# A change to a kernel

A Trainium2 kernel in raw Bass. Each change is traced through the code before it is run; then its result is given, and at the end why.

## The inputs

From the reference program:

~~~python
kernel_name = 'mk_seq_postln_d1_jaxref_r4_0c7530'
_drawn_inputs = setup_inputs
def setup_inputs(seed: int=0):
    np.random.seed(seed)
    _w = jnp.asarray
    def _L0_attn_setup():
        import jax, jax.numpy as jnp
        import numpy as np
        B, T, D = (1, 1024, 256)
        H, KD, VD = (16, 64, 64)
        MIN_THETA, MAX_THETA = (1.0, 10000.0)
        def _sin_cos(t, d, dtype):
            half = d // 2
            p = jnp.arange(half, dtype=dtype) / (half - 1)
            thetas = MIN_THETA * (MAX_THETA / MIN_THETA) ** p
            pos = jnp.arange(t, dtype=dtype)[:, None] / thetas[None, :]
            return (jnp.sin(pos), jnp.cos(pos))
        def _rope(x, sin, cos):
            d = x.shape[-1] // 2
            x_hi, x_lo = (x[..., :d], x[..., d:])
            y_lo = x_lo * cos + x_hi * sin
            y_hi = x_hi * cos - x_lo * sin
            return jnp.concatenate([y_lo, y_hi], axis=-1)
        key = jax.random.key(seed)
        k0, k1, k2 = jax.random.split(key, 3)
        x = jax.random.normal(k0, (B, T, D), dtype=jnp.float32)
        W_in = jax.random.normal(k1, ((2 * KD + VD) * H, D), dtype=jnp.float32) * 0.02
        b_in = jnp.zeros(((2 * KD + VD) * H,), dtype=jnp.float32)
        W_out = jax.random.normal(k2, (D, H * VD), dtype=jnp.float32) * 0.02
        b_out = jnp.zeros((D,), dtype=jnp.float32)
        return {'x': x, 'W_in': W_in, 'b_in': b_in, 'W_out': W_out, 'b_out': b_out}
    _L0_attn_in = _L0_attn_setup()
    def _L0_ffn_setup():
        import jax, jax.numpy as jnp
        import numpy as np
        N_EXPERTS = 16
        TOP_K = int(N_EXPERTS * 0.2)
        EPS = 1e-12
        key = jax.random.key(seed)
        ks = jax.random.split(key, 6)
        B, T, D, H, E = (4, 256, 256, 512, N_EXPERTS)
        x = jax.random.normal(ks[0], (B, T, D), dtype=jnp.float32)
        gate = jax.random.normal(ks[1], (D, E), dtype=jnp.float32)
        W1 = jax.random.normal(ks[2], (E, D, H), dtype=jnp.float32) * (1.0 / np.sqrt(D))
        b1 = jax.random.normal(ks[3], (E, H), dtype=jnp.float32) * 0.02
        W2 = jax.random.normal(ks[4], (E, H, D), dtype=jnp.float32) * (1.0 / np.sqrt(H))
        b2 = jax.random.normal(ks[5], (E, D), dtype=jnp.float32) * 0.02
        return {'x': x, 'gate': gate, 'W1': W1, 'b1': b1, 'W2': W2, 'b2': b2}
    _L0_ffn_in = _L0_ffn_setup()
    _d = {'L0_attn_x': _L0_attn_in['x'], 'L0_attn_W_in': _L0_attn_in['W_in'], 'L0_attn_b_in': _L0_attn_in['b_in'], 'L0_attn_W_out': _L0_attn_in['W_out'], 'L0_attn_b_out': _L0_attn_in['b_out'], 'L0_ffn_gate': _L0_ffn_in['gate'], 'L0_ffn_W1': _L0_ffn_in['W1'], 'L0_ffn_b1': _L0_ffn_in['b1'], 'L0_ffn_W2': _L0_ffn_in['W2'], 'L0_ffn_b2': _L0_ffn_in['b2']}
    _x0 = _d['L0_attn_x']
    _d['L0_attn_x'] = jax.random.normal(jax.random.fold_in(jax.random.key(seed), 1), (4, 1024, 256), dtype=_x0.dtype)
    del _x0
    return _d
def setup_inputs(seed=0):
    import zlib
    import numpy as np
    out = dict(_drawn_inputs(seed))
    spreads = {'L0_attn_b_in': (0.0, 0.1), 'L0_attn_b_out': (0.0, 0.1)}
    factors = {'L0_ffn_b1': 5.124, 'L0_ffn_b2': 3.541}
    for name, (base, spread) in spreads.items():
        noise = np.random.default_rng([zlib.crc32(name.encode()), seed]).standard_normal(out[name].shape)
        drawn = base * np.exp(spread * noise) if base else spread * noise
        out[name] = jnp.asarray(drawn.astype(out[name].dtype))
    for name, factor in factors.items():
        out[name] = (out[name] * factor).astype(out[name].dtype)
    return out
~~~

## The kernel

This version passes the check below. Parts that the changes do not touch are left out, as marked.

~~~python
from contextlib import ExitStack
import numpy as np
import concourse.bass as bass
from concourse import mybir
ALU = mybir.AluOpType
ACT = mybir.ActivationFunctionType
AX_X = mybir.AxisListType.X
F32 = mybir.dt.float32
F32R = mybir.dt.float32r
BF16 = mybir.dt.bfloat16
I32 = mybir.dt.int32
U32 = mybir.dt.uint32
P = 128
B, T, D = 4, 1024, 256
# ... lines 15 to 17 left out
TILES = NTOK // P
# ... lines 19 to 40 left out
P_SIZE = 5120
# ... lines 42 to 50 left out
def root_guess(engine, link, variance, value, root, factor):
    link(engine.tensor_scalar(value, variance, EPS, None, ALU.add))
    link(engine.tensor_copy(factor, value.bitcast(I32)))
    link(engine.tensor_scalar(root.bitcast(I32), factor, -0.5, float(0x5F3759DF), ALU.mult, ALU.add))
def root_step(engine, link, value, root, factor):
    link(engine.tensor_tensor(factor, root, root, ALU.mult))
    link(engine.tensor_tensor(factor, factor, value, ALU.mult))
    link(engine.tensor_scalar(factor, factor, -0.5, 1.5, ALU.mult, ALU.add))
    link(engine.tensor_tensor(root, root, factor, ALU.mult))
# ... lines 60 to 81 left out
def attention_phase(nc, A, dram, shared):
    x, W_in, b_in, W_out, cosT, sinT = A["x"], A["W_in"], A["b_in"], A["W_out"], A["cos"], A["sin"]
    xsplit, wsplit = dram["xsplit"], dram["wsplit"]
    hilo = dram["hilo"]
    vo = shared["vo"]
    with ExitStack() as ctx:
# ... lines 88 to 105 left out
        prob = sb("prob", [P, P_SIZE], F32)
# ... lines 107 to 150 left out
        w_raw_qk = prob[:, 0:PAIRS * 2 * D].rearrange("p (n h d) -> p n h d", n=PAIRS, h=2)
# ... lines 152 to 172 left out
        prob_r = prob[:].bitcast(F32R)
# ... lines 174 to 191 left out
        def probs(k):
            w = key_unit(k)[2]
            return prob[:, P_PLACE[k]:P_PLACE[k] + 2 * w].rearrange("p (h w) -> p h w", h=2)
        block = ctx.enter_context(nc.Block())
        @block.sync
        def _(sp):
# ... lines 198 to 219 left out
            for c, t in enumerate((yT, inv)):
# ... lines 221 to 223 left out
            for t, src in ((shared["bout"], A["b_out"].rearrange("(a d) -> a d", a=1).broadcast_to([P, D])),
# ... lines 225 to 228 left out
            for i, (what, p) in enumerate(W_UNITS):
# ... lines 230 to 251 left out
            def put_halves(n, s, c):
# ... lines 253 to 257 left out
                for a, t in enumerate((hi, lo)):
# ... lines 259 to 279 left out
            xn = dram["xn"][:, E_:E_ + D].rearrange("(b t p) d -> b p t d", b=B, p=P)
            def move_tile(b, place, i):
                rows = x1[:, b % 2 * TB + i, :]
                if place == LN_STORE and b < B - 1:
                    sp.wait_ge(m["normed"], TB * b + i + 1)
                    sp.dma_start(xn[b][:, i, :], rows).then_inc(m["x_st"], 16)
# ... lines 286 to 288 left out
            def turn(it, place):
                for i, (e, ahead) in enumerate(SP_ORDER):
# ... lines 291 to 318 left out
            for i in range(SUMS):
                rows = dram[f"sum{i}"].rearrange("(t p) d -> p t d", p=P)[:, TILES if i == 0 else 0:TILES + 1, :]
                sp.dma_start(rows, zeros.broadcast_to([P, rows.shape[1], D])).then_inc(shared["sums_in"], 16)
# ... lines 322 to 329 left out
        def _(pool):
# ... lines 331 to 343 left out
            def link(ins):
                links[0] += 1
                ins.then_inc(m["ln_chain"], 1)
                pool.wait_ge(m["ln_chain"], links[0])
            def roots(b, j):
# ... lines 349 to 354 left out
                if j == 3:
                    link(nc.gpsimd.tensor_scalar(factor, mv[:, :, 0], -1.0, None, ALU.mult))
                    nc.gpsimd.tensor_tensor(shift, factor, root, ALU.mult).then_inc(m["ln_ready"], 1)
            def turn(it, phase, order):
                for e, ahead in order:
# ... lines 360 to 364 left out
                    if kind == "p":
# ... lines 366 to 374 left out
                        nc.gpsimd.tensor_tensor(two, two, bout[:].rearrange("p (a d) -> p a d", a=1).broadcast_to([P, 2, D]),
                                                ALU.add).then_inc(m["biased"], 1)
# ... lines 377 to 379 left out
                    elif kind == "a":
# ... lines 381 to 384 left out
                        nc.gpsimd.tensor_tensor(roped[:], rot[:, 0, :], rot[:, 1, :],
                                                ALU.subtract if half else ALU.add).then_inc(m["added"], 1)
                    elif kind == "l":
                        pool.wait_ge(m["added"], 4 * n + q + 1)
                        pool.wait_ge(m["hi_done"], 4 * n + q + 1)
                        nc.gpsimd.tensor_tensor(lo[:, half, cs], roped[:], hi[:, half, cs].bitcast(F32),
                                                ALU.subtract).then_inc(m["lo_done"], 1)
# ... lines 392 to 398 left out
                    elif kind == "K":
# ... lines 400 to 404 left out
                        if q == 5:
                            wait_for(pool, m["d_fill"], 2 * n, n - 1)
                            sums, old = acc[:, 1], probs(4)
                        else:
                            pool.wait_ge(m["sum_p"], P_SUMS * n + q - 5)
                            sums = old = acc[:, 1, :, 512 - w:512]
                        nc.gpsimd.tensor_tensor(sums, old, probs(q), ALU.add).then_inc(m["sum_p"], 1)
            turns(turn, POOL_ORDER)
        @block.tensor
        def _(pe):
            pe.wait_ge(m["consts"], 5)
            def transposes(u, blocks):
# ... lines 417 to 420 left out
                for i, block_ in enumerate(blocks):
# ... lines 422 to 428 left out
            def late_transposes():
                x_transposes(EARLY - NW, NX)
                pe.wait_ge(m["wo_in"], 16)
                for i, (r, c) in enumerate(WO_UNITS):
# ... lines 433 to 436 left out
            for u, (what, p) in enumerate(W_UNITS):
# ... lines 438 to 571 left out
        def _(act):
# ... lines 573 to 581 left out
            def finish_high_halves():
                high_halves(EARLY, NW + NX)
                for i, (r, c) in enumerate(WO_UNITS):
# ... lines 585 to 656 left out
        def _(dve):
            def low_halves(first, end):
                for u in range(first, end):
# ... lines 660 to 664 left out
                    nc.vector.tensor_tensor(lo_part, src, hi_part.bitcast(F32), ALU.subtract)\
                        .then_inc(m["setup_lo"], 1)
            def v_bias():
                dve.wait_ge(m["wo_ev"], 4)
                nc.vector.tensor_scalar(vo[:], woT[:, 0, :], bias[:, 2, 0:1], None, ALU.mult).then_inc(m["vo_done"], 1)
                for p in range(1, PAIRS):
                    dve.wait_ge(m["vo_done"], p)
                    nc.vector.scalar_tensor_tensor(out=vo[:], in0=woT[:, p, :], scalar=bias[:, 2, p:p + 1], in1=vo[:],
                                                   op0=ALU.mult, op1=ALU.add).then_inc(m["vo_done"], 1)
# ... lines 674 to 689 left out
            def turn(it, phase, order):
                for e, ahead in order:
# ... lines 692 to 701 left out
                    elif kind == "M":
# ... lines 703 to 706 left out
                        if diagonal:
                            nc.vector.tensor_tensor_reduce(
                                masked[:, h, 0:w], a_ps[:, h, 0:w], causal[:, 512 - w:512], -1.0, -MASKED, ALU.add,
                                ALU.min, out).then_inc(a_max[h], 1)
                        else:
                            nc.vector.tensor_reduce(out, a_ps[:, h, 0:w], AX_X, ALU.max, negate=True)\
# ... lines 713 to 718 left out
                    elif kind == "r":
# ... lines 720 to 723 left out
                        for k, (src, tab) in enumerate(((1, cos), (0, sin)) if half == 0 else ((0, cos), (1, sin))):
                            ins = nc.vector.scalar_tensor_tensor(out=rot[:, k, :], in0=g_ps[:, src, :],
                                                                 scalar=bias[:, src, bass.ds(n % PAIRS, 1)],
                                                                 in1=tab[:, cs], op0=ALU.add, op1=ALU.mult)
# ... lines 728 to 731 left out
                        if n == 2 and q == 0:
                            dve.wait_ge(m["bout_sum"], 1)
                            dve.wait_ge(shared["small_in"], 32)
                            nc.vector.tensor_tensor(bout[:], y_ps[:, 0:D], bout[:], ALU.add).then_inc(m["bout_all"], 1)
                    elif kind == "k":
# ... lines 737 to 740 left out
                        sums = acc[:, 0, :, 512 - w:512]
# ... lines 742 to 744 left out
                        elif q == 1:
                            ins = nc.vector.tensor_tensor(sums, probs(0)[:, :, P:512], probs(1), ALU.add)
                        else:
                            dve.wait_ge(m["sum_d"], D_SUMS * n + q)
                            ins = nc.vector.tensor_tensor(sums, sums, probs(q), ALU.add)
                        ins.then_inc(m["sum_d"], 1)
                    elif kind == "R":
# ... lines 752 to 754 left out
                        nc.vector.reciprocal(part, part).then_inc(inv_done[c], 1)
                    elif kind == "G":
                        dve.wait_ge(inv_done[q], 4 * (n + 1))
                        dve.wait_ge(m["y_taken"], 2 * n + q + 1)
                        nc.vector.tensor_tensor(yT[:, q, :], yT[:, q, :], inv[:, q, :], ALU.mult)\
                            .then_inc(m["g_done"], 1)
                    elif kind == "o":
# ... lines 762 to 768 left out
                        nc.vector.tensor_tensor(rows, t_ps[:], rows, ALU.add).then_inc(m["o_done"], 1)
# ... lines 770 to 773 left out
E_, TOPK, HID = 16, 3, 512
# ... lines 775 to 778 left out
SLOT_TILES = (NTOK * TOPK + E_ * (P - 1)) // P
SLOT_TILES += -SLOT_TILES % XIN
GRP = 4
PLACES = 4
def routing_phase(nc, A, dram, S):
    bout, gate = S["bout"], S["gate"]
    w1, w2, b1T = S["w1"], S["w2"], S["b1T"]
    src_i, dst_i, etile, ident = (S[k] for k in "src_i dst_i etile ident".split())
    with ExitStack() as ctx:
        def sb(name, shape, dt):
            return ctx.enter_context(nc.sbuf_tensor(name, shape, dt))
        b1row = sb("b1row", [E_, HID], F32)
        tri = sb("tri", [P, P], BF16)
        ones = sb("ones", [P, P], BF16)
        stats = sb("r_stats", [P, TB, 6], F32)
        mv = sb("r_mv", [P, TB, 2], F32)
        r = [sb(f"r_ln_{i}", [P, TB], F32) for i in range(4)]
        HOT = 4
        BATCHES = TOPK * TILES // HOT
        PLACES_HOT = 3
        LG = 8
        GROUPS = TILES // LG
        GROUP_ORDER = (2, 0, 1, 3)
        UNITS_DONE = (TILES - LG) // 2
        xtt = sb("xtt", [P, 2, 512], F32)
        prob = sb("gprob", [P, TILES, E_], F32)
        tmp = sb("gtmp", [P, TILES, E_], F32)
        red = sb("red", [P, 2, TILES], F32)
        top = sb("top", [P, TILES, 8], F32)
        topi = sb("topi", [P, TILES, 8], U32)
        topf = sb("topf", [P, TOPK, TILES], F32)
        io16 = sb("io16", [P, E_], F32)
        iot = sb("iot", [P, SLOT_TILES], F32)
        early = sb("early", [P, TOPK + 3, TILES * E_], F32)
        oh = early[:, 0:TOPK, :].rearrange("p k (t e) -> p k t e", e=E_)
        mask = early[:, TOPK, :].rearrange("p (t e) -> p t e", e=E_)
        slots, inc = early[:, TOPK + 1, :], early[:, TOPK + 2, :]
        hot = early[:].rearrange("p k c -> p (k c)").bitcast(BF16)
        ends = [int(c) for c in np.cumsum([0] + [PLACES_HOT * HOT * c for c in (P, SLOT_TILES, 2 * SLOT_TILES)])]
        row_hot = hot[:, ends[0]:ends[1]].rearrange("p (s i c) -> p s i c", s=PLACES_HOT, i=HOT)
        tile_hot = hot[:, ends[1]:ends[2]].rearrange("p (s i c) -> p s i c", s=PLACES_HOT, i=HOT)
        coded = hot[:, ends[2]:ends[3]].rearrange("p (s i v c) -> p s i v c", s=PLACES_HOT, i=HOT, v=2)
        maskb = sb("gmaskb", [P, TILES, E_], BF16)
        pads = sb("pads", [P, E_, TILES], F32)
        cnt = sb("cnt", [P, 6, E_], F32)
        cnti = sb("cnti", [P, 2, E_], I32)
        begun = sb("begun", [E_, SLOT_TILES], BF16)
        back, both, decoded = (c[:].rearrange("p a b -> p (a b)")[:, 0:4 * SLOT_TILES]
                               .rearrange("p (i c) -> p i c", i=4) for c in (tmp, prob, pads))
        slotf = sb("slotf", [P, TOPK, TILES], F32)
        sloti = sb("sloti", [P, 3, TOPK, TILES], I32)
        row_of = sb("row_of", [P, TOPK * TILES], BF16)
        tile_of = sb("tile_of", [P, TOPK * TILES], BF16)
        part = sb("part", [P, 1], F32)
        unused = sb("unused", [P, SLOT_TILES], F32)
        ioq = sb("ioq", [P, P], BF16)
        ef = sb("ef", [1, SLOT_TILES], F32)
        tr_ps = ctx.enter_context(nc.psum_tensor("tr_ps", [P, 2, 512], F32))
        lg_ps = ctx.enter_context(nc.psum_tensor("lg_ps", [P, 512], F32))
        b1_ps = ctx.enter_context(nc.psum_tensor("b1_ps", [P, 512], F32))
        pre_ps = ctx.enter_context(nc.psum_tensor("pre_ps", [P, 512], F32))
        all_ps = ctx.enter_context(nc.psum_tensor("all_ps", [P, 512], F32))
        lt_ps = [all_ps, pre_ps]
        lt_sb = [slots, inc]
        bb_ps = ctx.enter_context(nc.psum_tensor("bb_ps", [P, 512], F32))
        x1_in = [ctx.enter_context(nc.semaphore(f"x1_in{b}")) for b in range(2)]
        def logits_of(i):
            return (lg_ps, bb_ps)[i % 2][:].rearrange("p (t e) -> p t e", e=E_)[:, 0:LG, :]
        def tiles_of(i):
            return slice(GROUP_ORDER[i] * LG, GROUP_ORDER[i] * LG + LG)
        names = ("r_slots r_begun r_ef r_row r_tile r_part r_code r_inv r_stored r_w r_small r_const r_chain "
                 "r_x1 r_xtr r_xtt r_lg r_lt r_lgt r_b1 r_rs r_sub "
                 "r_exp r_mask r_pre r_gates r_gst").split()
        m = {k: ctx.enter_context(nc.semaphore(k)) for k in names}
        block = ctx.enter_context(nc.Block())
        @block.sync
        def _(sp):
            xn = dram["xn"][:, E_:E_ + D].rearrange("(b t p) d -> b p t d", b=B, p=P)
            for b in range(2):
                sp.dma_start(S["x1a"][:, b * TB:(b + 1) * TB, :], xn[b]).then_inc(x1_in[b], 16)
            sp.dma_start(b1row[:], A["b1"]).then_inc(m["r_small"], 16)
# ... lines 860 to 865 stand in the diff
                sp.dma_start(first[:, b * TB:(b + 1) * TB, :], S["x1a"][:, b * TB:(b + 1) * TB, :]).then_inc(S["sums_in"], 16)
            sp.wait_ge(m["r_x1"], LG)
            sp.dma_start(first[:, 2 * TB:4 * TB, :], S["x1b"][:]).then_inc(S["sums_in"], 16)
            sp.wait_ge(m["r_xtr"], UNITS_DONE)
# ... lines 870 to 877 stand in the diff
        def _(pool):
            pool.memset(tri[:], -1.0).then_inc(m["r_const"], 1)
            pool.memset(ones[:], 1.0).then_inc(m["r_const"], 1)
            pool.memset(pads[:], 0.0).then_inc(m["r_const"], 1)
            pool.iota(io16[:], pattern=[[1, E_]], base=0, channel_multiplier=0,
                      allow_small_or_imprecise_dtypes=True).then_inc(m["r_const"], 1)
            pool.iota(iot[:], pattern=[[1, SLOT_TILES]], base=0, channel_multiplier=0,
                      allow_small_or_imprecise_dtypes=True).then_inc(m["r_const"], 1)
            for t, pattern, base, mult in ((ioq, [[1, P]], 0, 0), (unused, [[0, SLOT_TILES]], NTOK, 1),
                                           (part, [[0, 1]], 1, 1)):
                pool.iota(t[:], pattern=pattern, base=base, channel_multiplier=mult,
                          allow_small_or_imprecise_dtypes=True).then_inc(m["r_const"], 1)
            pool.wait_ge(m["r_const"], 8)
            pool.affine_select(out=tri[:], in_=tri[:], compare_op=ALU.is_ge, fill=0.0, base=0,
                               pattern=[[-1, P]], channel_multiplier=1).then_inc(m["r_const"], 1)
        @block.tensor
        def _(pe):
            def turn_b1():
                pe.wait_ge(m["r_small"], 16)
                for c in range(HK):
                    ins = nc.tensor.transpose(b1_ps[:, c * E_:(c + 1) * E_], b1row[:, c * P:(c + 1) * P],
                                              ident[0:E_, 0:E_])
                ins.then_inc(m["r_b1"], 1)
            def gate_logits(u):
                pe.wait_ge(m["r_xtt"], u + 1)
                if u >= 4 and u % 2 == 0:
                    pe.wait_ge(m["r_lt"], u // 2 - 1)
                x_cols = xtt[:, u % 2, :].rearrange("p (i k c) -> p i k c", i=2, k=DK)
                for k in range(DK):
                    ins = nc.tensor.matmul(lt_ps[u // 2 % 2][0:E_, (u % 2) * 256:(u % 2) * 256 + 256], gate[:, k, :],
                                           x_cols[:, :, k, :], start=(k == 0), stop=(k == DK - 1),
                                           skip_group_check=True)
                ins.then_inc(m["r_lg"], 1)
            def turn_logits(v):
                pe.wait_ge(m["r_lt"], v + 1)
                if v >= 4 and v % 2 == 0:
                    pe.wait_ge(m["r_sub"], v // 2 - 1)
                for i in range(4):
                    ins = nc.tensor.transpose(logits_of(v // 2)[:, 4 * (v % 2) + i, :],
                                              lt_sb[v % 2][0:E_, i * P:(i + 1) * P], ident[0:E_, 0:E_])
                ins.then_inc(m["r_lgt"], 1)
            UNITS = TILES // 2
            for u in range(UNITS):
                if GROUP_ORDER[u // 4] < 2:
                    pe.wait_ge(x1_in[GROUP_ORDER[u // 4]], 16)
                if u >= UNITS_DONE:
                    pe.wait_ge(m["r_x1"], 2 * (u - UNITS_DONE) + 2)
                if u >= 2:
                    pe.wait_ge(m["r_xtt"], u - 1)
                for i in range(2):
                    for k in range(DK):
                        ins = nc.tensor.transpose(tr_ps[:, u % 2, (2 * i + k) * P:(2 * i + k + 1) * P],
                                                  token_rows(S, GROUP_ORDER[u // 4] * LG + 2 * (u % 4) + i)
                                                  [:, k * P:(k + 1) * P], ident[:])
                ins.then_inc(m["r_xtr"], 1)
                if u >= 1:
                    gate_logits(u - 1)
                if u >= 3 and u % 2 == 1:
                    turn_logits(u // 2 - 1)
                if u == UNITS_DONE - 1:
                    turn_b1()
            gate_logits(UNITS - 1)
            turn_logits(UNITS // 2 - 1)
            pe.wait_ge(m["r_mask"], GROUPS)
            pe.wait_ge(m["r_const"], 9)
            chosen = maskb[:].rearrange("p t e -> p e t")
            nc.tensor.matmul(all_ps[:], ones[:], chosen, start=True, stop=True)
            nc.tensor.matmul(pre_ps[:], tri[:], chosen, start=True, stop=True).then_inc(m["r_pre"], 1)
            def count_begun():
                pe.wait_ge(m["r_begun"], 1)
                nc.tensor.matmul(b1_ps[0:1, 0:SLOT_TILES], ones[0:E_, 0:1], begun[:], start=True, stop=True)\
                    .then_inc(m["r_ef"], 1)
            for a in range(BATCHES):
                pe.wait_ge(m["r_row"], a + 1)
                pe.wait_ge(m["r_code"], a + 1)
                pe.wait_ge(m["r_part"], a + 1)
                for b in range(HOT):
                    c0 = b % 2 * 2 * SLOT_TILES
                    ins = nc.tensor.matmul(tr_ps[:, b // 2, c0:c0 + 2 * SLOT_TILES], row_hot[:, a % PLACES_HOT, b, :],
                                           coded[:, a % PLACES_HOT, b].rearrange("p v c -> p (v c)"),
                                           start=(a == 0 and b % 2 == 0), stop=(a == BATCHES - 1),
                                           skip_group_check=True)
                ins.then_inc(m["r_inv"], 1)
                if a == 2:
                    count_begun()
        @block.scalar
        def _(act):
            def take_logits(v):
                act.wait_ge(m["r_lg"], 2 * v + 2)
                if v >= 2:
                    act.wait_ge(m["r_lgt"], v - 1)
                nc.scalar.activation(lt_sb[v % 2][0:E_, :], lt_ps[v % 2][0:E_, :], ACT.Copy).then_inc(m["r_lt"], 1)
            def take_transposes(u):
                act.wait_ge(m["r_xtr"], u + 1)
                if u >= 2:
                    act.wait_ge(m["r_lg"], u - 1)
                nc.scalar.activation(xtt[:, u % 2, :], tr_ps[:, u % 2, :], ACT.Copy).then_inc(m["r_xtt"], 1)
                if u >= 2 and u % 2 == 0:
                    take_logits(u // 2 - 1)
            def normalize(i):
                row = token_rows(S, TILES - LG + i)
                act.wait_ge(m["r_rs"], 1)
                nc.scalar.activation(row, row, ACT.Identity, bias=r[3][:, i:i + 1], scale=r[1][:, i:i + 1])\
                    .then_inc(m["r_x1"], 1)
            def exponents(g):
                ts = tiles_of(g)
                act.wait_ge(m["r_sub"], g + 1)
                nc.scalar.activation(prob[:, ts], tmp[:, ts], ACT.Exp).then_inc(m["r_exp"], 1)
            for u in range(TILES // 2):
                take_transposes(u)
                if 4 <= u < UNITS_DONE:
                    normalize(u - 4)
                if u == UNITS_DONE:
                    act.wait_ge(m["r_x1"], LG)
                    act.dma_start(dram["xn"][:, E_:E_ + D].rearrange("(b t p) d -> b p t d", b=B, p=P)[B - 1], S["x1b"][:, TB:2 * TB, :])\
                        .then_inc(m["r_stored"], 16)
                if u % 4 == 2 and u >= 6:
                    exponents(u // 4 - 1)
            take_logits(TILES // 4 - 1)
            exponents(GROUPS - 1)
            for a in range(BATCHES):
                s = a % PLACES_HOT
                act.wait_ge(m["r_tile"], a + 1)
                if a >= PLACES_HOT:
                    act.wait_ge(m["r_inv"], a - PLACES_HOT + 1)
                nc.scalar.activation(coded[:, s, :, 1, :], tile_hot[:, s], ACT.Copy, scale=float(a + 1))\
                    .then_inc(m["r_code"], 1)
                nc.scalar.activation(coded[:, s, :, 0, :], tile_hot[:, s], ACT.Identity, scale=part[:, 0:1])\
                    .then_inc(m["r_part"], 1)
        @block.vector
        def _(dve):
            chain = [0]
            def link(ins):
                chain[0] += 1
                ins.then_inc(m["r_chain"], 1)
                dve.wait_ge(m["r_chain"], chain[0])
            def bc(ap, n):
                return ap.rearrange("p (t a) -> p t a", a=1).broadcast_to([P, ap.shape[1], n])
            def bt(ap, n):
                return ap.rearrange("p (t a) -> p t a", t=1).broadcast_to([P, n, ap.shape[1]])
            V = nc.vector
            for i in range(LG):
                ins = V.bn_stats(stats[:, i, :], token_rows(S, TILES - LG + i))
            link(ins)
            for i in range(LG):
                ins = V.bn_aggr(mv[:, i, :], stats[:, i, :])
            link(ins)
            value, root, factor, shift = (part_[:] for part_ in r)
            root_guess(V, link, mv[:, :, 1], value, root, factor)
            for _ in range(3):
                root_step(V, link, value, root, factor)
            V.scalar_tensor_tensor(out=shift, in0=mv[:, :, 0], scalar=-1.0, in1=root, op0=ALU.mult,
                                   op1=ALU.mult).then_inc(m["r_rs"], 1)
# ... lines 1031 to 1074 stand in the diff
                link(V.tensor_reduce(cnt[0:E_, 5, 0:1], cnt[0:E_, 4, :], AX_X, ALU.add))
                V.tensor_scalar(begun[:], iot[0:E_, :], cnt[0:E_, 5, 0:1], None, ALU.is_ge).then_inc(m["r_begun"], 1)
            gate_weights()
            dve.wait_ge(m["r_pre"], 1)
            link(V.tensor_reduce(cnt[:, 0, :], all_ps[:].rearrange("p (e t) -> p e t", e=E_), AX_X, ALU.add))
            link(V.tensor_scalar(cnti[:, 0, :], cnt[:, 0, :], float(P - 1), None, ALU.add))
            link(V.tensor_scalar(cnti[:, 1, :], cnti[:, 0, :], 7, None, ALU.logical_shift_right))
            link(V.tensor_copy(cnt[:, 2, :], cnti[:, 1, :]))
            link(V.scalar_tensor_tensor(out=pads[:, 1:E_, 0], in0=cnt[:, 2, 0:E_ - 1], scalar=float(P),
                                        in1=cnt[:, 0, 0:E_ - 1], op0=ALU.mult, op1=ALU.subtract))
            link(V.tensor_tensor_scan(inc, all_ps[:], pads[:].rearrange("p e t -> p (e t)"), 0.0, ALU.add, ALU.add))
            link(V.tensor_tensor(slots, pre_ps[:], inc, ALU.add))
            per_choice = slots.rearrange("p (k e t) -> p k t e", k=1, e=E_).broadcast_to([P, TOPK, TILES, E_])
            link(V.tensor_tensor(oh, oh, per_choice, ALU.mult))
            link(V.tensor_reduce(slotf[:], oh, AX_X, ALU.add))
            link(V.tensor_copy(sloti[:, 0], slotf[:]))
            V.tensor_scalar(sloti[:, 1], sloti[:, 0], P - 1, None, ALU.bitwise_and)
            link(V.tensor_scalar(sloti[:, 2], sloti[:, 0], 7, None, ALU.logical_shift_right))
            V.tensor_copy(row_of[:], sloti[:, 1].rearrange("p k t -> p (k t)"))
            V.tensor_copy(tile_of[:], sloti[:, 2].rearrange("p k t -> p (k t)")).then_inc(m["r_slots"], 1)
            dve.wait_ge(m["r_slots"], 1)
            for a in range(BATCHES):
                s, some = a % PLACES_HOT, slice(HOT * a, HOT * (a + 1))
                if a >= PLACES_HOT:
                    dve.wait_ge(m["r_inv"], a - PLACES_HOT + 1)
                    dve.wait_ge(m["r_code"], a - PLACES_HOT + 1)
                V.tensor_tensor(tile_hot[:, s], bt(ioq[:, 0:SLOT_TILES], HOT), bc(tile_of[:, some], SLOT_TILES),
                                ALU.is_equal).then_inc(m["r_tile"], 1)
                V.tensor_tensor(row_hot[:, s], bt(ioq[:], HOT), bc(row_of[:, some], P), ALU.is_equal)\
                    .then_inc(m["r_row"], 1)
                if a == 1:
                    begun_experts()
            dve.wait_ge(m["r_ef"], 1)
            link(V.tensor_scalar(ef[:], b1_ps[0:1, 0:SLOT_TILES], float(E_ - 1), None, ALU.min))
            link(V.tensor_copy(etile[:], ef[:]))
            dve.wait_ge(m["r_inv"], BATCHES)
            dve.wait_ge(m["r_gst"], 16)
            found = tr_ps[:, :, 0:4 * SLOT_TILES]
            V.tensor_reduce(both.rearrange("p (u s) c -> p u (s c)", u=2),
                            found.rearrange("p u (v c) -> p u c v", v=2), AX_X, ALU.add)
            for u in range(2):
                codes = found[:, u].rearrange("p (v s c) -> p v s c", v=2, s=2)[:, :, 1, :]
                ins = V.scalar_tensor_tensor(out=back[:, 2 * u:2 * u + 2, :], in0=codes, scalar=0.5,
                                             in1=bc(ioq[:, 2 * u:2 * u + 2], SLOT_TILES), op0=ALU.is_gt, op1=ALU.mult)
            link(ins)
            place, row, which, more = (decoded[:, i, :] for i in range(4))
            V.tensor_tensor(both[:, 0:2, :], both[:, 0:2, :], both[:, 2:4, :], ALU.add)
            link(V.tensor_reduce(which, back.rearrange("p i c -> p c i"), AX_X, ALU.add))
            V.tensor_scalar(row, both[:, 0, :], -1.0, 0.0, ALU.add, ALU.max)
            link(V.scalar_tensor_tensor(out=place, in0=both[:, 1, :], scalar=float(HOT), in1=which, op0=ALU.mult,
                                        op1=ALU.add))
            V.tensor_scalar(src_i[:], place, -float(HOT), 0.0, ALU.add, ALU.max)
            link(V.scalar_tensor_tensor(out=more, in0=place, scalar=0.5, in1=unused[:], op0=ALU.is_lt, op1=ALU.mult))
            link(V.tensor_scalar(src_i[:], src_i[:], TILES - 1, None, ALU.bitwise_and))
            link(V.tensor_copy(which, src_i[:]))
            link(V.scalar_tensor_tensor(out=place, in0=which, scalar=float(P), in1=row, op0=ALU.mult, op1=ALU.add))
            V.tensor_copy(src_i[:], place)
            V.tensor_tensor(dst_i[:], place, more, ALU.add)
def expert_phase(nc, A, dram, S):
    src_i, dst_i = S["src_i"], S["dst_i"]
    w1, w2, b1T, etile, ident = S["w1"], S["w2"], S["b1T"], S["etile"], S["ident"]
    with ExitStack() as ctx:
        def sb(name, shape, dt):
            return ctx.enter_context(nc.sbuf_tensor(name, shape, dt))
        def psum(name):
            return ctx.enter_context(nc.psum_tensor(name, [P, 2, 512], F32))
        xin = sb("xin", [P, XIN, E_ + D], F32)
        xT = sb("mxT", [P, 2, D], F32)
        w1_now = sb("w1_now", [P, 2, DK, HID], F32)
        hT = sb("hT", [P, 2, HID], F32)
        y = sb("y", [P, 2, D], F32)
        x_ps, h_ps, yo_ps = psum("x_ps"), psum("h_ps"), psum("yo_ps")
        names = "m_xtr m_xT m_w1 m_h m_hT m_y m_biased m_ytaken".split()
        biases = S["x1a"]
        m = {k: ctx.enter_context(nc.semaphore(k)) for k in names}
        xs_ld = [ctx.enter_context(nc.semaphore(f"xs_ld{s}")) for s in range(XIN)]
        ys_st = [ctx.enter_context(nc.semaphore(f"ys_st{s}")) for s in range(2)]
        block = ctx.enter_context(nc.Block())
        LOOPS = SLOT_TILES // XIN - 1
        def done(t):
# ... lines 1155 to 1158 left out
        def _(pool):
            def gather(t):
                pool.indirect_dma_start(
                    out=xin[:, t % XIN, :], out_offset=None, in_=dram["xn"],
# ... lines 1163 to 1166 left out
            for t in range(SLOT_TILES):
# ... lines 1168 to 1173 left out
                pool.indirect_dma_start(
                    out=dram[f"sum{t % SUMS}"], out_offset=bass.IndirectOffsetOnAxis(ap=dst_i[:, t:t + 1], axis=0),
                    in_=y[:, t % 2, :], in_offset=None, compute_op=ALU.add).then_inc(ys_st[t % 2], 16)
# ... lines 1177 to 1252 left out
        def _(dve):
# ... lines 1254 to 1258 left out
            def take_hT(t, s):
# ... lines 1260 to 1262 left out
                for c in range(HK):
                    ins = nc.vector.tensor_scalar(hT[:, s, c * P:(c + 1) * P], h_ps[:, s, c * P:(c + 1) * P],
                                                  b1T[:, c, bass.ds(e, 1)], 0.0, ALU.add, ALU.max)
                ins.then_inc(m["m_hT"], 1)
            def add_bias(t, s):
# ... lines 1268 to 1271 left out
                nc.vector.tensor_tensor(y[:, s, :], yo_ps[:, s, 0:D],
                                        biases[:, bass.ds(e, 1), :].rearrange("p a d -> p (a d)"), ALU.add)\
# ... lines 1274 to 1294 left out
def combine_phase(nc, A, dram, S, out):
    SIZES = (4, 8, 8, 8, 4)
    ENDS = [sum(SIZES[:g + 1]) for g in range(len(SIZES))]
    GROUPS = len(SIZES)
    with ExitStack() as ctx:
# ... lines 1300 to 1308 left out
        ld = [ctx.enter_context(nc.semaphore(f"got_ld{g}")) for g in range(GROUPS)]
# ... lines 1310 to 1314 left out
        def _(sp):
            for g in range(GROUPS):
                for i in range(SUMS):
                    sp.dma_start(got[i][:, rows(g), :],
                                 dram[f"sum{i}"].rearrange("(t p) d -> p t d", p=P)[:, rows(g), :]).then_inc(ld[g], 16)
            for g in range(GROUPS):
                sp.wait_ge(m["c_out"], ENDS[g])
                sp.dma_start(out_v[:, rows(g), :], got[1][:, rows(g), :]).then_inc(m["c_stored"], 16)
            sp.wait_ge(m["c_stored"], 16 * GROUPS)
        @block.gpsimd
        def _(pool):
            for g in range(GROUPS):
                pool.wait_ge(ld[g], 32)
                nc.gpsimd.tensor_tensor(got[0][:, rows(g), :], got[0][:, rows(g), :], got[1][:, rows(g), :], ALU.add)\
                    .then_inc(m["c_added"], 1)
        @block.scalar
        def _(act):
            act.wait_ge(m["c_eps"], 1)
            for g in range(GROUPS):
# ... lines 1334 to 1341 left out
        def _(dve):
            chain = [0]
            V = nc.vector
            def link(ins):
                chain[0] += 1
                ins.then_inc(m["c_chain"], 1)
                dve.wait_ge(m["c_chain"], chain[0])
# ... lines 1349 to 1357 left out
            def scales(g):
                dve.wait_ge(m["c_std"], g + 1)
                root, first, a, rs, shift = (r[:, i, rows(g)] for i in range(5))
                link(V.reciprocal(first, root))
                link(V.tensor_tensor(a, first, first, ALU.mult))
                link(V.scalar_tensor_tensor(out=root, in0=mv[:, rows(g), 1], scalar=EPS, in1=a, op0=ALU.add, op1=ALU.mult))
                link(V.tensor_scalar(a, root, -0.5, 1.5, ALU.mult, ALU.add))
                link(V.tensor_tensor(rs, first, a, ALU.mult))
                V.scalar_tensor_tensor(out=shift, in0=mv[:, rows(g), 0], scalar=-1.0, in1=rs, op0=ALU.mult,
                                       op1=ALU.mult).then_inc(m["c_rs"], 1)
            moments(0)
            for g in range(GROUPS):
                if g + 1 < GROUPS:
                    moments(g + 1)
                scales(g)
def post_ln_block(nc, A, dram, out):
    with ExitStack() as ctx:
# ... lines 1375 to 1381 left out
        attention_phase(nc, A, dram, S)
        S.update(x1a=sb("x1a", [P, 2 * TB, D], F32), src_i=sb("src_i", [P, SLOT_TILES], I32), dst_i=sb("dst_i", [P, SLOT_TILES], I32),
                 etile=sb("etile", [1, SLOT_TILES], I32), biases_in=ctx.enter_context(nc.semaphore("biases_in")))
        with ExitStack() as inner:
# ... lines 1386 to 1388 left out
            routing_phase(nc, A, dram, S)
            expert_phase(nc, A, dram, S)
        combine_phase(nc, A, dram, S, out)
def scratch(nc):
    shapes = {"xsplit": [B, P, 2 * DK * T], "wsplit": [PAIRS + PAIRS // 2, P, 2 * DK * 256], "hilo": [2, 2, P, 2, T], "xn": [NTOK, E_ + D]}
# ... lines 1394 to 1422 left out
~~~

## The check

Each version is built for the chip and then run in the instruction-level simulator with its race detector on. The run must end, and the outputs must be finite and agree with the reference within bounds. A version can fail by a data race, a semaphore race, a deadlock, NaN or inf, wrong values, a read of memory that it has not written, or a refusal by the build. The simulator fills memory that was never written with NaN and refuses most reads of bytes that still belong to an earlier tile.

## Change 1, to the kernel above

~~~diff
--- before.py
+++ after.py
@@ -860,6 +860,8 @@
             for e in range(E_):
                 sp.dma_start(w1[:, e], A["W1"][e].rearrange("(k p) h -> p k h", p=P)).then_inc(m["r_w"], 16)
                 sp.dma_start(w2[:, e], A["W2"][e].rearrange("(k p) d -> p k d", p=P)).then_inc(m["r_w"], 16)
+            sp.wait_ge(m["r_gates"], GROUPS)
+            sp.dma_start(dram["xn"].rearrange("(t p) c -> p t c", p=P)[:, :, 0:E_], tmp[:]).then_inc(m["r_gst"], 16)
             first = dram["sum0"].rearrange("(t p) d -> p t d", p=P)
             for b in range(2):
                 sp.wait_ge(x1_in[b], 16)
@@ -870,8 +872,6 @@
             sp.wait_ge(S["sums_in"], 16 * (SUMS + 3))
             sp.dma_start(S["x1a"][:], A["b2"].rearrange("(a e) d -> a e d", a=1).broadcast_to([P, E_, D]))\
                 .then_inc(S["biases_in"], 16)
-            sp.wait_ge(m["r_gates"], GROUPS)
-            sp.dma_start(dram["xn"].rearrange("(t p) c -> p t c", p=P)[:, :, 0:E_], tmp[:]).then_inc(m["r_gst"], 16)
             sp.wait_ge(m["r_stored"], 16)
             sp.wait_ge(m["r_w"], 32 * E_)
         @block.gpsimd
@@ -1031,44 +1031,40 @@
             def choose(g):
                 ts = tiles_of(g)
                 dve.wait_ge(m["r_lgt"], 2 * (g + 1))
-                lg, some, sums = logits_of(g), red[:, 0, ts], red[:, 1, ts]
-                link(V.tensor_reduce(some, lg, AX_X, ALU.max))
-                V.tensor_tensor(tmp[:, ts], lg, bc(some, E_), ALU.subtract).then_inc(m["r_sub"], 1)
-                dve.wait_ge(m["r_exp"], g + 1)
-                link(V.tensor_reduce(some, prob[:, ts], AX_X, ALU.add))
-                link(V.reciprocal(sums, some))
-                link(V.tensor_tensor(prob[:, ts], prob[:, ts], bc(sums, E_), ALU.mult))
-                for t in range(ts.start, ts.stop):
-                    ins = V.max(top[:, t, :], prob[:, t, :])
+                lg = logits_of(g)
+                for i, t in enumerate(range(ts.start, ts.stop)):
+                    ins = V.max(top[:, t, :], lg[:, i, :])
                 link(ins)
-                for t in range(ts.start, ts.stop):
-                    ins = V.max_index(topi[:, t, :], top[:, t, :], prob[:, t, :])
-                link(ins)
-                V.tensor_reduce(some, top[:, ts, 0:TOPK], AX_X, ALU.add)
+                V.tensor_tensor(tmp[:, ts], lg, top[:, ts, 0:1].broadcast_to([P, LG, E_]), ALU.subtract)
+                for i, t in enumerate(range(ts.start, ts.stop)):
+                    ins = V.max_index(topi[:, t, :], top[:, t, :], lg[:, i, :])
+                ins.then_inc(m["r_sub"], 1)
+                dve.wait_ge(m["r_sub"], g + 1)
                 link(V.tensor_copy(topf[:, :, ts], topi[:, ts, 0:TOPK].rearrange("p t k -> p k t")))
                 for k in range(TOPK):
                     ins = V.tensor_tensor(oh[:, k, ts], bt(io16[:], LG), bc(topf[:, k, ts], E_), ALU.is_equal)
                 link(ins)
-                link(V.tensor_scalar(some, some, 1e-12, None, ALU.max))
-                V.reciprocal(sums, some)
                 link(V.tensor_tensor(mask[:, ts], oh[:, 0, ts], oh[:, 1, ts], ALU.add))
                 V.tensor_tensor(maskb[:, ts], mask[:, ts], oh[:, 2, ts], ALU.add).then_inc(m["r_mask"], 1)
-            def weigh(ts):
-                n = ts.stop - ts.start
+            def weigh(g):
+                ts = tiles_of(g)
+                some, sums = red[:, 0, ts], red[:, 1, ts]
+                dve.wait_ge(m["r_mask"], g + 1)
+                dve.wait_ge(m["r_exp"], g + 1)
                 link(V.tensor_tensor(tmp[:, ts], prob[:, ts], maskb[:, ts], ALU.mult))
-                V.tensor_tensor(tmp[:, ts], tmp[:, ts], bc(red[:, 1, ts], E_), ALU.mult).then_inc(m["r_gates"], 1)
+                link(V.tensor_reduce(some, tmp[:, ts], AX_X, ALU.add))
+                link(V.reciprocal(sums, some))
+                link(V.tensor_tensor(tmp[:, ts], tmp[:, ts], bc(sums, E_), ALU.mult))
             dve.wait_ge(m["r_const"], 9)
             for g in range(GROUPS):
                 choose(g)
                 if g < GROUPS - 1:
-                    dve.wait_ge(m["r_mask"], g + 1)
-                    weigh(tiles_of(g))
+                    weigh(g)
                 if g == 2:
                     dve.wait_ge(m["r_b1"], 1)
                     V.tensor_copy(b1T[:].rearrange("p c e -> p (c e)"), b1_ps[:, 0:HK * E_])
             def gate_weights():
-                dve.wait_ge(m["r_mask"], GROUPS)
-                weigh(tiles_of(GROUPS - 1))
+                weigh(GROUPS - 1)
             def begun_experts():
                 link(V.tensor_tensor_scan(cnt[:, 3, :], cnt[:, 2, :], pads[:, 0, 0:E_], 0.0, ALU.add, ALU.add))
                 link(V.tensor_tensor(cnt[0:E_, 4, :], cnt[0:E_, 3, :], ident[0:E_, 0:E_], ALU.mult))
~~~

### Trace

1. The diff, hunk by hunk.
- Sync queue, first hunk: the wait `sp.wait_ge(m["r_gates"], GROUPS)` and the store of `tmp` into `dram["xn"]` columns 0:16 (`r_gst` +16) move up, to just after the w1/w2 loads and before the `first` stores.
- Sync queue, second hunk: the same two lines are removed from after the `biases_in` load.
- Vector queue: `choose(g)` takes top-8 from the logits in PSUM instead of from probabilities; `r_sub` is now incremented by the last `max_index`; softmax sums are dropped.
- Vector queue: `weigh(g)` takes g, waits on `r_mask` and `r_exp`, normalises the masked exponentials; its last instruction is wrapped in `link` and no longer increments `r_gates`.
- The calls become `weigh(g)` and `weigh(GROUPS - 1)`; the `r_mask` waits move inside.

2. Who increments `r_gates`? The old line was `V.tensor_tensor(tmp[:, ts], tmp[:, ts], bc(red[:, 1, ts], E_), ALU.mult).then_inc(m["r_gates"], 1)`, run four times (three in the loop, one in `gate_weights`). The new line is `link(V.tensor_tensor(tmp[:, ts], tmp[:, ts], bc(sums, E_), ALU.mult))`, and `link` does `ins.then_inc(m["r_chain"], 1)`. The increment goes to `r_chain`, not `r_gates`.

3. Does another printed line increment `r_gates`? The name occurs in `names` ("r_exp r_mask r_pre r_gates r_gst") and in the sync wait. The scalar queue increments `r_lt`, `r_xtt`, `r_x1`, `r_exp`, `r_stored`, `r_code`, `r_part`. The tensor queue increments `r_b1`, `r_lg`, `r_lgt`, `r_xtr`, `r_pre`, `r_ef`, `r_inv`. Pool increments `r_const`. Vector, after the change, increments `r_chain`, `r_rs`, `r_sub`, `r_mask`, `r_begun`, `r_slots`, `r_tile`, `r_row`. The routing function is printed whole apart from lines the diff shows, and `m` is local to that function. So in the routing phase `r_gates` gets zero increments, and `GROUPS = TILES // LG` with TILES = 4096 / 128 = 32 gives 4. The wait is for 4.

4. Could the wait be satisfied by a leftover value? `r_gates` is allocated from `nc.semaphore(k)` inside this phase's ExitStack. A nonzero start would have made the earlier version's wait meaningless; nothing printed seeds it. The sync queue therefore stays at `sp.wait_ge(m["r_gates"], GROUPS)`.

5. What follows on the sync queue? The store that increments `r_gst` is never issued. Vector then reaches `dve.wait_ge(m["r_gst"], 16)` after the batches and stays there too. The `first` stores, the x1a reload with `biases_in`, and the end of the block also never come. Sync and vector both remain blocked, so the block cannot end.

6. Would the moved position alone have blocked? With the increments present, `r_gates` reaches 4 from vector work that depends on `r_lgt`, `r_exp`, `r_const`, and through the tensor queue on `x1_in` and `r_x1`. The x1 loads are issued before the wait, and the `first` stores are not waited on by vector, scalar or tensor in printed lines. So the move itself creates no cycle; the missing increment is the cause.

7. Is the vector part before that reachable and sound? `lg = logits_of(g)` is a PSUM view [128, 8, 16] of one bank. `V.max(top[:, t, :], lg[:, i, :])` has one PSUM input and an SBUF output. `V.max_index(topi[:, t, :], top[:, t, :], lg[:, i, :])` has `top` in SBUF and the logits in PSUM: one PSUM tensor input, within the limit the Trainium skill gives for VectorE. The subtract has `lg` in PSUM and `top[:, ts, 0:1]` broadcast to [128, 8, 16], legal in shape.

8. Is `tmp` published by `r_sub` on the last `max_index`? For g = 0: the subtract writes `tmp[:, 16:24]`, eight `max_index` follow, the eighth increments `r_sub` to 1, and scalar waits for `r_sub` ≥ 1 before reading `tmp`. The subtract carries no increment, so publication rests on in-order completion within one engine. The Trainium skill calls the VectorE queue strict FIFO; the old code relied on the same shape for `bn_stats` and others. It also frees the logits bank for `turn_logits(v)` at v = 4, which waits `r_sub` ≥ 1, after all its reads have been issued and the last has completed.

9. Does `weigh` overwrite `tmp` before scalar has read it? It waits `r_exp` ≥ g+1 first, so the `Exp` of that group is done. `maskb` is covered by `r_mask` ≥ g+1. `red` is written by linked instructions. `topi` is read after `dve.wait_ge(m["r_sub"], g + 1)`. Mathematically exp(l − max) masked and divided by its masked sum equals the renormalised top-3 softmax. No earlier fault appears.

10. Does the last `weigh` sit before `all_ps` reductions without trouble? `gate_weights()` runs with `r_exp` ≥ 4, from `exponents(GROUPS - 1)`, whose `r_sub` ≥ 4 comes from `choose(3)`. No circular wait exists there, so vector proceeds to the batches; scalar and tensor follow through `r_tile`, `r_row` and `r_inv` to the end.

11. Weighing: every printed access before the stop is ordered, and the operand checks close. The one certain fault, on every schedule, is the sync wait for `r_gates` ≥ 4 with no increment left in the phase, which also starves vector at `r_gst` ≥ 16. The forecast is that the run stops without ending, with sync and vector waiting for ever.

Verdict before the run: it deadlocks (chance of passing: 3 in 100).

### Result

The version deadlocked.

~~~text
DeadlockException: Deadlock detected!
simulate(): machine quiescent with 17 timeline(s) still parked — deadlock:
  core 0 I-21530: parked on SemWait { wait: SyncWait { sync_type: semaphore, id: 211, ant_name: Some("r_gates"), wait_mode: sem_ge_imm, wait_value: Some(4), wait_reg: None }, receive_overhead_ns: 0 }
  core 0 I-22451: parked on SemWait { wait: SyncWait { sync_type: semaphore, id: 212, ant_name: Some("r_gst"), wait_mode: sem_ge_imm, wait_value: Some(16), wait_reg: None }, receive_overhead_ns: 7 }
  core 0 I-22478: parked on SemWait { wait: SyncWait { sync_type: semaphore, id: 97, ant_name: Some("barrier_Pool_Activation_PE_DVE_SP_release"), wait_mode: sem_ge_imm, wait_value: Some(1), wait_reg: None }, receive_overhead_ns: 4 }
[cut]
~~~

## Trying a fix

Steps 2 to 5 found it: sync is parked on `r_gates` >= 4 and vector on `r_gst` >= 16; the message is cut after a Pool barrier wait. The last multiply of `weigh` must increment `r_gates` itself, so that each count also means that its `tmp` group is written.

~~~diff
--- before.py
+++ after.py
@@ -1055,5 +1055,5 @@
                 link(V.tensor_reduce(some, tmp[:, ts], AX_X, ALU.add))
                 link(V.reciprocal(sums, some))
-                link(V.tensor_tensor(tmp[:, ts], tmp[:, ts], bc(sums, E_), ALU.mult))
+                V.tensor_tensor(tmp[:, ts], tmp[:, ts], bc(sums, E_), ALU.mult).then_inc(m["r_gates"], 1)
             dve.wait_ge(m["r_const"], 9)
             for g in range(GROUPS):
~~~

Four calls of `weigh` bring `r_gates` to 4, so the moved store issues and `r_gst` reaches 16. Dropping the last link is safe: `tmp` is next overwritten through `back`, after `r_gst`, and no group's `red` slice is reused. `link` keeps its own count. Vector had already reached `r_gst`, so earlier waits close. What remains is that the values of the new gate formula and the later phases have not been checked yet; the formula looks equal to the old one. Chance of passing: 93 in 100.

The patched version passed the check.

The run confirms that the four increments let the store issue and the routing and later phases finish with values in bounds; the patched version was not run on a chip. The patch cures the fault and gives up nothing of the change. The cause's "a Pool barrier wait" is too narrow: `barrier_Pool_Activation_PE_DVE_SP_release` names five engines, and the message does not say which one waits. The printed code shows no second place to mend.

## Why change 1 failed

The rule that decides comes from the code: a wait for a count can pass only if enough increments of that same semaphore are still issued, and an increment of another one does not count. Before the change, each final multiply of `weigh` carried its own `.then_inc(m["r_gates"], 1)`, which protected both the wait and the store behind it. A chip would hang too, since the Trainium skill's page on debugging hangs lists unsatisfiable semaphore waits as a cause; not run there.

The trace in hindsight. The forecast of a deadlock was right. Step 3, which looked for another increment of `r_gates` on the queues and found none, decided it, and step 5 foresaw the second stall on the vector queue. The line defining `NTOK` is left out, so the 4096 in step 3 was inferred from `B, T, D = 4, 1024, 256`; the message confirms the resulting 4.

The patched version keeps the earlier store, and it passed, so step 6 holds: the move alone makes no cycle. It also keeps the new operands and the order around `tmp` of steps 7 to 10, and the check accepted them.

To carry over. When a change rewrites the last instruction of a helper, list every semaphore its old `.then_inc` raised and check that each remaining wait on it, here the one before a store moved in the same change, still has enough increments.
